# A change to a kernel

A Trainium2 kernel in raw Bass. Each change is traced through the code before it is run; then its result is given, and at the end why.

## The inputs

From the reference program:

~~~python
kernel_name = 'mk_conv_seq_d1_conv_nhwc768_a81cee'
_drawn_inputs = setup_inputs
def setup_inputs(seed: int = 0):
    np.random.seed(seed)
    _w = jnp.asarray
    def _rec_inputs():
        import jax
        import jax.numpy as jnp
        _gk = jax.random.key(seed)
        x = -4.65e-05 + 0.9999 * jax.random.normal(jax.random.fold_in(_gk, 1), (4, 128, 128, 768), jnp.float32)
        return x
    x = _rec_inputs()
    def _L0_conv_setup():
        import jax, jax.numpy as jnp
        import numpy as np
        B, H, W, C = (4, 128, 128, 768)
        NUM_BLOCKS = 8
        BLOCK = C // NUM_BLOCKS
        HSF = 1
        SCALE = 0.02
        LAMBD = 0.01
        HARD_FRAC = 1.0
        def softshrink(v, lambd):
            return jnp.where(v > lambd, v - lambd, jnp.where(v < -lambd, v + lambd, 0.0))
        key = jax.random.key(seed)
        ks = jax.random.split(key, 5)
        return {'x': jax.random.normal(ks[0], (B, H, W, C), dtype=jnp.float32), 'w1': SCALE * jax.random.normal(ks[1], (2, NUM_BLOCKS, BLOCK, BLOCK * HSF), dtype=jnp.float32), 'b1': SCALE * jax.random.normal(ks[2], (2, NUM_BLOCKS, BLOCK * HSF), dtype=jnp.float32), 'w2': SCALE * jax.random.normal(ks[3], (2, NUM_BLOCKS, BLOCK * HSF, BLOCK), dtype=jnp.float32), 'b2': SCALE * jax.random.normal(ks[4], (2, NUM_BLOCKS, BLOCK), dtype=jnp.float32)}
    _L0_conv_all = _L0_conv_setup()
    _L0_conv_in = {k: v for k, v in _L0_conv_all.items() if k in ('w1', 'b1', 'w2', 'b2', )}
    del _L0_conv_all
    return {
        "x": x,
        "L0_conv_w1": _L0_conv_in["w1"],
        "L0_conv_b1": _L0_conv_in["b1"],
        "L0_conv_w2": _L0_conv_in["w2"],
        "L0_conv_b2": _L0_conv_in["b2"],
    }
def setup_inputs(seed=0):
    import zlib
    import numpy as np
    out = dict(_drawn_inputs(seed))
    spreads = {}
    factors = {'L0_conv_b1': 8.0}
    for name, (base, spread) in spreads.items():
        noise = np.random.default_rng([zlib.crc32(name.encode()), seed]).standard_normal(out[name].shape)
        drawn = base * np.exp(spread * noise) if base else spread * noise
        out[name] = jnp.asarray(drawn.astype(out[name].dtype))
    for name, factor in factors.items():
        out[name] = (out[name] * factor).astype(out[name].dtype)
    return out
~~~

## The kernel

This version passes the check below. Parts that the changes do not touch are left out, as marked.

~~~python
from contextlib import ExitStack
import concourse.bass as bass
from concourse import mybir
ACT = mybir.ActivationFunctionType
ALU = mybir.AluOpType
F32 = mybir.dt.float32
F32R = mybir.dt.float32r
B, H, W, C = 4, 128, 128, 768
NB = 8
CB = C // NB
LAMBD = 0.01
HC = H // 2 + 1
HS = H // 2 - 1
HALF = 64
KW = W // 2 + 1
PAIRS = 2
STEPS = B * NB // PAIRS
BIG = 128
SMALL = 2 * CB - BIG
CUT = BIG - CB
CG = 4
LINE_SIZES = [CG] * 22 + [3, 2, 2, 1]
LINE_GROUPS = [(sum(LINE_SIZES[:i]), n) for i, n in enumerate(LINE_SIZES)]
NG = len(LINE_GROUPS)
assert sum(LINE_SIZES) == CB and NG % 2 == 0
RING = 5
# ... lines 27 to 42 stand in the diff
NU = len(GROUP_PAIRS)
EDGES = 1
PARTS = [(u, h) for u in range(NU) for h in range(-(-len(GROUP_PAIRS[u]) // 2))]
NP = len(PARTS)
LATE = 12
FOLD_ROWS = 10
FOLDS = -(-HALF // FOLD_ROWS)
# ... lines 50 to 55 stand in the diff
PIECES = HALF // LOAD_ROWS
STORES = 2 * len(STORE_AFTER)
COLS = {}
_at = 0
for _name, _n in (("fwd_w", W), ("fwd_w_odd", W), ("fwd_h", H), ("inv_h", H), ("inv_w_even", W), ("inv_w_odd", W),
                  ("merge_even", H), ("merge_odd", H)):
    COLS[_name] = (_at, _at + _n)
    _at += _n
TABLE = _at
FWD = 2 * W
MIX = {}
_at = 0
for _name, _n in (("w1_small_small", 2 * SMALL), ("w1_big", 2 * CB), ("w2_big", 2 * CB), ("w1_small_big", BIG),
                  ("w2_small", 2 * CB), ("b1", 2), ("b2", 2 * CB)):
    MIX[_name] = (_at, _at + _n)
    _at += _n
MIXED = _at
# ... lines 73 to 116 left out
def mixing_layout(w1, b1, w2, b2):
    import numpy as np
    w1, b1, w2, b2 = (np.asarray(a, dtype=np.float32) for a in (w1, b1, w2, b2))
    out = np.zeros((NB, 128, MIXED), np.float32)
    def part(name):
        a, b = MIX[name]
        return out[:, :, a:b]
    for name, w in (("w1_big", w1), ("w2_big", w2)):
# ... lines 125 to 127 left out
    for lo in (0, SMALL):
        rows = slice(lo, lo + SMALL)
        o = part("w1_small_big")
        o[:, rows, 0:CB], o[:, rows, CB:] = w1[1][:, CUT:], w1[0][:, CUT:, 0:CUT]
        o = part("w2_small")
        o[:, rows, 0:CB], o[:, rows, CB:] = w2[1][:, CUT:], w2[0][:, CUT:]
        part("w1_small_small")[:, rows, rows] = w1[0][:, CUT:, CUT:]
        part("b1")[:, rows, 1] = b1[1][:, CUT:]
# ... lines 136 to 138 left out
def build(nc, x, mix, table, out):
    with ExitStack() as ctx:
        def sb(name, shape, dt=F32):
# ... lines 142 to 168 stand in the diff
        cleared = sem("cleared")
        x_loaded = [[sem(f"x_loaded{p}_{i}") for i in range(PIECES)] for p in range(PAIRS)]
# ... lines 171 to 180 left out
        line_done = sem("line_done")
        line_act = sem("line_act")
        line_dve = sem("line_dve")
# ... lines 184 to 202 left out
        shrunk = sem("shrunk")
        merge_done = sem("merge_done")
# ... lines 205 to 227 stand in the diff
        Z_BANK, BIG_BANK, SMALL_BANK, OUT_BANK = 0, 1, 3, 4
        E_BANK = OUT_BANK + 1
        ROW0_BANK = 4
        def line_bank(stage, g):
            return (g + ROW0_BANK + 1) % 8 if stage == 0 else g % 8
        def row_bank(g):
# ... lines 234 to 249 stand in the diff
            c, n = LINE_GROUPS[g]
            return ring[g % RING][:, 0:n, 0:127], xs[p][:, 1:128, c:c + n].rearrange("p h c -> p c h")
        def pack_moves(g, a=0, b=128):
            c, n = LINE_GROUPS[g]
            return ring[g % RING][:, 0:n, a:b], ydg[:, a:b, c:c + n].rearrange("p k c -> p c k")
        def spectrum(kw):
            if kw in (0, KW - 1):
                return yedge, (0 if kw == 0 else 2)
            return ydg, 2 * kw
        def evens(u):
            return [a for a, _ in GROUP_PAIRS[u]]
        def odds(u):
            return [b for _, b in GROUP_PAIRS[u] if b is not None]
# ... lines 263 to 276 left out
        def out_banks(u, h):
            bank = OUT_BANK + 2 * out_set(u, h)
            return slice(bank, bank + 2)
        def set_before(u, h):
            return max([part_at(*o) for o in PARTS[:part_at(u, h) - 1] if out_set(*o) == out_set(u, h)], default=0)
        def small_rows(u):
            return BIG if odds(u) else SMALL
        def odd_rows(g):
            return max(HG * g, 1), min(HG * g + HG, H // 2)
        def mirror(t, a, b):
            return t[:, H - a:H - b:-1, :]
        with nc.Block() as block:
            @block.sync
            def _(sp):
                sp.dma_start(tab[:, 0:FWD], table[:, 0:FWD]).then_inc(fwd_loaded, 16)
                def load_x(n, b, p):
                    src = x[bass.ds(b, 1), :, :, bass.ds(n * CB, CB)].rearrange("o h w c -> (o w) h c")
                    for i in range(PIECES):
                        a, e = i * LOAD_ROWS, (i + 1) * LOAD_ROWS
                        for lo, hi in ((a, e + (e == HALF)), (H + 1 - e, H + 1 - max(a, 1))):
                            sp.dma_start(xs[p][:, lo:hi, :], src[:, lo:hi, :]).then_inc(x_loaded[p][i], 16)
                def load_weights(n):
                    sp.dma_start(wts[:], mix[bass.ds(n, 1)].rearrange("o p c -> (o p) c")).then_inc(weights_loaded, 16)
                load_x(0, 0, 0)
                sp.dma_start(tab[:, FWD:TABLE], table[:, FWD:TABLE]).then_inc(table_loaded, 16)
                load_weights(0)
                load_x(0, 1, 1)
                def step(t, last):
                    for p in range(PAIRS):
                        q = t * PAIRS + p
                        if p == PAIRS - 1 and not last:
                            sp.wait_ge(shrunk, NP * q + NP)
                            load_weights((q + 1) // B)
                        b = q % B
                        dst = out[bass.ds(b, 1), :, :, bass.ds(q // B * CB, CB)].rearrange("o h w c -> (o w) h c")
# ... lines 312 to 318 stand in the diff
                            a = e
                        sp.wait_ge(stored[p], (t + 1) * 16 * STORES)
                        if not last:
                            load_x((q + PAIRS) // B, (q + PAIRS) % B, p)
                with sp.Fori(0, STEPS - 1) as t:
                    step(t, False)
                step(STEPS - 1, True)
            @block.tensor
# ... lines 327 to 332 stand in the diff
                    for g in range(NG):
                        bank = line_bank(0, g)
# ... lines 335 to 341 stand in the diff
                        pe.wait_ge(line_pack_sems[who], PACKED_A[who] * q + upto(packer_a, g, who))
                        for j in range(LINE_GROUPS[g][1]):
                            o = ps[:, bank, j * 128:(j + 1) * 128]
                            slot = ring[g % RING][:, j, :]
                            pe.matmul(o[0:HALF], slot[:, 0:HALF], mat("fwd_w"), start=True, stop=True)
                            mm = pe.matmul(o[HALF:127], slot[:, HALF:127], mat("fwd_w_odd"), start=True, stop=True)
                        mm.then_inc(line_done, 1)
# ... lines 349 to 355 stand in the diff
                            pe.wait_ge(tail_packed, RING * q + g + 1)
                        for j in range(LINE_GROUPS[g][1]):
# ... lines 358 to 366 stand in the diff
                    if h == 0 and u in (1, 2):
                        pe.wait_ge(zbig_ready, NP * q + part_at(u - 1, 0))
# ... lines 369 to 373 left out
                    for k, kw in enumerate([a for a, _ in pairs] + [b for _, b in pairs if b is not None]):
                        t, s = spectrum(kw)
                        mm = pe.matmul(ps[:, z_bank(u, h), k * H:(k + 1) * H],
                                       t[:, s:s + 2, :].rearrange("p k c -> p (k c)")[:, 0:BIG], mat("fwd_h"),
                                       start=True, stop=True)
                    mm.then_inc(zbig_done, 1)
                def fwd_small(q, u):
                    if u > 1:
                        pe.wait_ge(zbig_ready, NP * q + last_part(u))
                    for k, pair in enumerate(GROUP_PAIRS[u]):
                        for i, kw in enumerate(pair):
                            if kw is not None:
                                t, s = spectrum(kw)
                                mm = pe.matmul(ps[i * SMALL:(i + 1) * SMALL, z_bank(u, "small"), k * H:(k + 1) * H],
                                               t[:, s + 1, CUT:CB], mat("fwd_h"), start=True, stop=True)
                    mm.then_inc(zsmall_done, 1)
                def mix1_whole(q, u):
# ... lines 391 to 394 left out
                    n = len(evens(u)) * H
                    for i in range(halves(u)):
                        cols = slice(i * n, (i + 1) * n)
                        o = ps[:, BIG_BANK + i, 0:n]
                        pe.matmul(o, w1_parts(w1lo)[1], zhi[:, cols], start=True, stop=False)
# ... lines 400 to 404 left out
                    for i in range(halves(u)):
                        cols = slice(i * n, (i + 1) * n)
                        mm = pe.matmul(ps[:, BIG_BANK + i, 0:n], w1_parts(w1hi)[1], zlo[:, cols], start=False, stop=False)
                    mm.then_inc(split_read, 1)
                    r = small_rows(u)
                    o = ps[0:r, SMALL_BANK, 0:n]
                    hi, lo = (w1_parts(w)[0][0:r, 0:r] for w in (w1hi, w1lo))
# ... lines 412 to 415 left out
                def mix1_columns(q, u):
                    n = len(evens(u)) * H
                    for i in range(halves(u)):
                        mm = pe.matmul(ps[i * SMALL:(i + 1) * SMALL, SMALL_BANK, 0:n],
                                       mix_part("w1_big")[:, BIG:2 * CB], zbig[u % 2][:, i * n:(i + 1) * n],
                                       start=False, stop=True)
                    mm.then_inc(small_mixed, 1)
                def mix1_rows(q, u):
                    n = len(evens(u)) * H
                    hi, lo = w1_parts(w1hi)[2], w1_parts(w1lo)[2]
                    zh, zl = zsmall_hi[u % 2], zsmall_lo[u % 2]
                    for w, z, stop in ((lo, zh, False), (hi, zh, False), (hi, zl, True)):
                        for i in range(halves(u)):
                            half = slice(i * SMALL, (i + 1) * SMALL)
                            mm = pe.matmul(ps[:, BIG_BANK + i, 0:n], w[half], z[half, 0:n], start=False, stop=stop)
                    mm.then_inc(big_mixed, 1)
                def mix2_outputs(u, h):
                    for k in range(len(part_pairs(u, h))):
                        for i in range(halves(u)):
                            yield (ps[:, out_banks(u, h).start + i, k * 2 * CB:(k + 1) * 2 * CB], 2 * h + k, i, k == 0)
                def mix2_whole(q, u):
                    pe.wait_ge(hbig_ready, NU * q + u + 1)
                    n = len(evens(u))
                    for h in range(-(-n // 2)):
                        if set_before(u, h):
                            pe.wait_ge(bias_done, NP * q + set_before(u, h))
                        for o, pair, i, first in mix2_outputs(u, h):
                            k = i * n + pair
                            mm = pe.matmul(o, hbig[:, k * H:(k + 1) * H], mix_part("w2_big"),
                                           start=first, stop=False, skip_group_check=True)
                    mm.then_inc(hbig_read, 1)
                def mix2_rows(q, u):
                    pe.wait_ge(hsmall_ready, NU * q + u + 1)
                    for h in range(-(-len(evens(u)) // 2)):
                        for o, pair, i, _ in mix2_outputs(u, h):
                            half = slice(i * SMALL, (i + 1) * SMALL)
                            mm = pe.matmul(o, hsmall[half, pair * H:(pair + 1) * H], mix_part("w2_small")[half],
                                           start=False, stop=True, skip_group_check=True)
                        mm.then_inc(mix2_done, 1)
                def merge(q):
                    pe.wait_ge(shrunk, NP * q + part_at(EDGES, 0))
                    pe.wait_ge(bias_done, NP * q + part_at(NU - 3, 0))
                    o = ps[:, E_BANK, 0:2 * CB].rearrange("p (k c) -> p k c", k=2)
                    pe.matmul(o, mat("merge_even"), edge[:, :, 0:CB], start=True, stop=False)
                    pe.matmul(o, mat("merge_odd"), edge[:, :, CB:2 * CB], start=False, stop=True).then_inc(merge_done, 1)
                def keep_warm(q, n):
# ... lines 462 to 490 stand in the diff
                    for p in range(PAIRS):
# ... lines 492 to 498 stand in the diff
                            if it == 1 and p == 0:
                                pe.wait_ge(signs_set, t + 1)
# ... lines 501 to 524 left out
                        inverse_lines(q)
                        first_rows(q)
                        for g in range(1, NF):
                            rows(q, g)
            @block.scalar
            def _(act):
                def pack_lines(q, p, g):
                    if g >= RING:
                        act.wait_ge(line_done, lines_before(q, 0, g - RING) + 1)
                    act.copy(*line_pack_moves(p, g)).then_inc(line_packed_act, 1)
# ... lines 535 to 551 stand in the diff
                    act.wait_ge(row0_copied, q + 1)
                    act.dma_start(ydg[127:128, :, :], row0[:]).then_inc(row0_moved, 16)
                    act.dma_start(yedge[127:128, 0:4:2, :],
                                  row0[0:2]).then_inc(row0_moved, 16)
                def early_pack(q, g):
                    act.wait_ge(shrunk, NP * q + last_part(NU - 3))
# ... lines 558 to 563 stand in the diff
                    dst = zbig[u % 2][:, 0:m * n].rearrange("p (i n) -> p i n", i=m)[:, :, 2 * h * H:2 * h * H + k]
                    act.copy(dst, ps[:, z_bank(u, h), 0:m * k].rearrange("p (i n) -> p i n", i=m)).then_inc(zbig_ready, 1)
                def round_big(q, u):
# ... lines 567 to 569 left out
                    n = halves(u) * len(evens(u)) * H
                    act.copy(zhi[:, 0:n], zbig[u % 2][:, 0:n]).then_inc(zhi_ready, 1)
                def round_small(q, u):
# ... lines 573 to 575 left out
                    n, r = len(GROUP_PAIRS[u]) * H, small_rows(u)
                    act.copy(zsmall_hi[u % 2][0:r, 0:n],
                             ps[0:r, z_bank(u, "small"), 0:n]).then_inc(zsmall_hi_ready, 1)
                def relu(q, u):
                    n, r, m = len(evens(u)) * H, small_rows(u), halves(u)
# ... lines 581 to 584 left out
                    act.activation(hbig[:, 0:m * n].rearrange("p (i n) -> p i n", i=m),
                                   ps[:, BIG_BANK:BIG_BANK + m, 0:n], ACT.Relu, bias=b1[:, 0:1]).then_inc(hbig_ready, 1)
# ... lines 587 to 589 left out
                    act.activation(hsmall[0:r, 0:n], ps[0:r, SMALL_BANK, 0:n], ACT.Relu,
                                   bias=b1[0:r, 1:2]).then_inc(hsmall_ready, 1)
                def step(t, last):
# ... lines 593 to 599 stand in the diff
                            w = wts[CB:BIG, a:b].rearrange("p (i c) -> p i c", i=2)[:, :, 0:CB]
                            act.mul(w, w, -1.0)
                            a = MIX["w1_small_big"][0]
                            w = wts[:, a:a + 2 * BIG].rearrange("p (i c) -> p i c", i=2)[:, :, 0:CB]
# ... lines 604 to 610 stand in the diff
                                for h in range(2):
                                    if (it, h) in PARTS:
# ... lines 613 to 621 left out
                        act.copy(ydg[:, 0:2, :].rearrange("p k c -> p (k c)"),
                                 ps[:, E_BANK, 0:2 * CB]).then_inc(merged, 1)
                        for g in range(2, RING):
# ... lines 625 to 631 stand in the diff
                            for g in range(RING):
                                pack_lines(q + 1, 1 - p, g)
                act.wait_ge(cleared, 1)
# ... lines 635 to 640 stand in the diff
            @block.vector
            def _(dve):
                def fold(q, p, i):
                    a, b = fold_rows(i)
                    xp, xm = xs[p][:, a:b, :], mirror(xs[p], a, b)
                    if i == FOLDS - 1:
                        edges = xs[p][:, 0:HALF + 1:HALF, :]
                        dve.tensor_tensor(edges, edges, edges, ALU.add)
                    dve.tensor_tensor(xp, xp, xm, ALU.add).then_inc(pair_sums, 1)
                    dve.wait_ge(pair_sums, FOLDS * q + i + 1)
                    dve.scalar_tensor_tensor(xm, xm, -2.0, xp, ALU.mult, ALU.add).then_inc(pairs_folded, 1)
                def pack_lines(q, p, g):
                    dve.wait_ge(line_done, lines_before(q, 0, g - RING) + 1)
                    dve.tensor_copy(*line_pack_moves(p, g)).then_inc(line_packed_dve, 1)
# ... lines 655 to 682 stand in the diff
                    n = halves(u) * len(evens(u)) * H
                    dve.tensor_tensor(zlo[:, 0:n], zbig[u % 2][:, 0:n], zhi[:, 0:n], ALU.subtract).then_inc(zlo_ready, 1)
                    n, r = len(GROUP_PAIRS[u]) * H, small_rows(u)
                    dve.wait_ge(zsmall_hi_ready, NU * q + u + 1)
                    dve.tensor_tensor(zsmall_lo[u % 2][0:r, 0:n], ps[0:r, z_bank(u, "small"), 0:n],
                                      zsmall_hi[u % 2][0:r, 0:n], ALU.subtract).then_inc(zsmall_ready, 1)
                def shrink(q, u, h):
                    pairs, m = part_pairs(u, h), halves(u)
                    ne, at = len(pairs), part_at(u, h)
                    n = m * ne * 2 * CB
                    v, c = biased[at % 2][:, 0:n], clamped[:, 0:n]
                    def parts(t):
                        return t.rearrange("p (i k c) -> p i k c", i=m, c=2 * CB)
                    d = ps[:, out_banks(u, h), 0:ne * 2 * CB][:, 0:m].rearrange("p i (k c) -> p i k c", c=2 * CB)
                    b2 = mix_part("b2").rearrange("p (i k c) -> p i k c", i=1, k=1).broadcast_to([128, m, ne, 2 * CB])
                    dve.wait_ge(mix2_done, NP * q + at)
# ... lines 699 to 705 stand in the diff
                    dve.wait_ge(clamp_done, NP * q + at)
                    first = 0
                    if (u, h) == (EDGES, 0):
                        dve.tensor_tensor(edge[:], parts(v)[:, :, 0, :], parts(c)[:, :, 0, :], ALU.subtract)
                        first = 1
                    lo = 2 * pairs[first][0]
                    dst = ydg[:, lo:lo + 2 * m * (ne - first), :].rearrange("p (k i r) c -> p i k (r c)", i=m, r=2)
                    dve.tensor_tensor(dst, parts(v)[:, :, first:ne, :], parts(c)[:, :, first:ne, :],
                                      ALU.subtract).then_inc(shrunk, 1)
                def add_halves(q, p, g):
                    a, b = odd_rows(g)
                    xm = mirror(xs[p], a, b)
                    u, v = (ps[:, row_bank(g) + i, 0:HG * CB].rearrange("p (h c) -> p h c", c=CB) for i in (0, 1))
# ... lines 719 to 738 stand in the diff
                        dve.wait_ge(x_loaded[p][piece], times * 32)
                def fold_in(q, t, p, it):
                    for i in FOLD_IN[it]:
# ... lines 742 to 748 stand in the diff
                    remainder(q, 0)
                    remainder(q, 1)
                def step(t, last):
                    for p in range(PAIRS):
                        q = t * PAIRS + p
                        fold_next = not (last and p == PAIRS - 1)
# ... lines 755 to 763 left out
                                fold_in(q, t, p, it)
                        dve.wait_ge(merged, q + 1)
# ... lines 766 to 802 stand in the diff
    import numpy as np
    import concourse.bacc as bacc
# ... lines 805 to 809 left out
    args = [nc.dram_tensor(f"in_{name}", a.shape, mybir.dt.from_np(a.dtype), kind="ExternalInput").ap()
            for name, a in arrays.items()]
    out = nc.dram_tensor("out", (B, H, W, C), F32, kind="ExternalOutput").ap()
# ... lines 813 to 815 left out
~~~

## The check

Each version is built for the chip and then run in the instruction-level simulator with its race detector on. The run must end, and the outputs must be finite and agree with the reference within bounds. A version can fail by a data race, a semaphore race, a deadlock, NaN or inf, wrong values, a read of memory that it has not written, or a refusal by the build. The simulator fills memory that was never written with NaN and refuses most reads of bytes that still belong to an earlier tile.

## Change 1, to the kernel above

~~~diff
--- before.py
+++ after.py
@@ -27,16 +27,19 @@
 def packer_a(g):
     return "act" if g < RING + 2 or g % 3 == 2 else "dve"
 def packer_h(g):
-    return "act" if g < RING or g % 3 == 2 else "dve"
-def mover(stage, g):
-    if stage == 0 and g < 4:
+    if g < RING or g in (10, 16, 22):
         return "act"
-    return "dve" if g % 2 else "act"
+    return "dve" if g % 2 else "pool"
+def mover(g):
+    return "dve" if g >= 4 and g % 2 else "act"
 def upto(owner, g, who):
     return sum(owner(i) == who for i in range(g + 1))
 PACKED_A = {who: upto(packer_a, NG - 1, who) for who in ("act", "dve")}
-PACKED_H = {who: upto(packer_h, NG - 1, who) for who in ("act", "dve")}
-MOVED = {who: [upto(lambda g, s=s: mover(s, g), NG - 1, who) for s in (0, 1)] for who in ("act", "dve")}
+PACKED_H = {who: upto(packer_h, NG - 1, who) for who in ("act", "dve", "pool")}
+MOVED = {who: upto(mover, NG - 1, who) for who in ("act", "dve")}
+UNITS = [(g, g + 1) for g in range(0, 22, 2)] + [(g,) for g in range(22, NG)]
+NUNITS = len(UNITS)
+UNIT_OF = {g: i for i, unit in enumerate(UNITS) for g in unit}
 GROUP_PAIRS = ([[(6, 7), (8, 9), (10, 11), (12, 13)], [(0, 64), (14, 15), (16, 17), (18, 19)]]
                + [[(k + i, k + i + 1) for i in range(0, 8, 2)] for k in range(20, 60, 8)]
                + [[(60, 61), (62, 63)], [(2, 3), (4, 5)], [(1, None)]])
@@ -50,6 +53,10 @@
 FOLD_IN = {1: (0, 1, 2), 2: (3,), 3: (4,), 4: (5,), 5: (6,)}
 HG = 5
 NF = HC // HG
+PLAIN = 4
+HEAD = HG * PLAIN
+TAIL = H - HEAD
+POOL_MINUS = (5, 7, 9, 11)
 FIRST_LINES = 22
 STORE_AFTER = (1, 3, 5, 7, 9, 11, 12)
 LOAD_ROWS = 16
@@ -142,27 +149,43 @@
             return ctx.enter_context(nc.sbuf_tensor(name, shape, dt))
         def sem(name):
             return ctx.enter_context(nc.semaphore(name))
+        def base():
+            return -(-nc.sbuf_base // 32) * 32
+        def over(name, shape, dt, at, words):
+            return nc.alloc_sbuf_tensor_at(name, shape, dt, offset=at + 4 * words)
+        area = base()
+        sb("area", [128, TAIL * CB])
+        ylo = over("ylo", [128, TAIL, CB], F32R, area, 0)
+        ucopy = over("ucopy", [128, TAIL, CB], F32, area, 0)
+        zbig = [over(f"zbig{j}", [128, 8 * H], F32, area, 8 * H * j) for j in range(2)]
+        zhi = over("zhi", [128, 8 * H], F32R, area, 16 * H)
+        zlo = over("zlo", [128, 8 * H], F32R, area, 24 * H)
+        zsmall_hi = [over(f"zsmall_hi{j}", [128, 4 * H], F32R, area, (32 + 4 * j) * H) for j in range(2)]
+        zsmall_lo = [over(f"zsmall_lo{j}", [128, 4 * H], F32R, area, (40 + 4 * j) * H) for j in range(2)]
+        hbig = over("hbig", [128, 8 * H], F32, area, 48 * H)
+        hsmall = over("hsmall", [128, 4 * H], F32, area, 56 * H)
+        biased = [over(f"biased{j}", [128, 8 * CB], F32, area, 60 * H + 8 * CB * j) for j in range(2)]
+        clamped = over("clamped", [128, 8 * CB], F32, area, 60 * H + 16 * CB)
+        edge = over("edge", [128, 2, 2 * CB], F32, area, 60 * H + 24 * CB)
+        assert 60 * H + 28 * CB == TAIL * CB
+        tab_at = base()
         tab = sb("tab", [128, TABLE])
+        odd_lo = over("odd_lo", [128, W], F32R, tab_at, COLS["inv_w_odd"][0])
+        odd_hi = sb("odd_hi", [128, W], F32R)
+        even_hi = sb("even_hi", [128, W], F32R)
+        even_lo = sb("even_lo", [128, W], F32R)
         xs = [sb(f"x{p}", [W, H, CB]) for p in range(PAIRS)]
+        y_at = base()
         ydg = sb("ydg", [128, 128, CB])
+        yhi = over("yhi", [128, 128, CB], F32R, y_at, 0)
         yedge = sb("yedge", [128, 4, CB])
         row0 = sb("row0", [128, CB])
+        turn = sb("turn", [1, 1])
+        ring = [sb(f"ring{j}", [128, CG, 128]) for j in range(RING)]
+        w1hi = sb("w1hi", [128, 3 * BIG], F32R)
+        wts_at = base()
         wts = sb("wts", [128, MIXED])
-        zbig = [sb(f"zbig{j}", [128, 8 * H]) for j in range(2)]
-        zhi = sb("zhi", [128, 8 * H], F32R)
-        zlo = sb("zlo", [128, 8 * H], F32R)
-        zsmall_hi = [sb(f"zsmall_hi{j}", [128, 4 * H], F32R) for j in range(2)]
-        zsmall_lo = [sb(f"zsmall_lo{j}", [128, 4 * H], F32R) for j in range(2)]
-        w1hi = sb("w1hi", [128, 3 * BIG], F32R)
-        w1lo = sb("w1lo", [128, 3 * BIG], F32R)
-        hbig = sb("hbig", [128, 8 * H])
-        hsmall = sb("hsmall", [128, 4 * H])
-        shrink_or_v = sb("shrink_or_v", [128, 3 * 4 * 2 * CB])
-        biased = [shrink_or_v[:, j * 8 * CB:(j + 1) * 8 * CB] for j in range(2)]
-        clamped = shrink_or_v[:, 16 * CB:24 * CB]
-        ucopy = [shrink_or_v[:, j * HG * CB:(j + 1) * HG * CB].rearrange("p (h c) -> p h c", c=CB) for j in range(4)]
-        edge = sb("edge", [128, 2, 2 * CB])
-        ring = [sb(f"ring{j}", [128, CG, 128]) for j in range(RING)]
+        w1lo = over("w1lo", [128, MIXED], F32R, wts_at, 0)
         ps = ctx.enter_context(nc.psum_tensor("ps", [128, 8, 512], F32))
         fwd_loaded = sem("fwd_loaded")
         table_loaded = sem("table_loaded")
@@ -205,23 +228,32 @@
         merged = sem("merged")
         packed_act = sem("packed_act")
         packed_dve = sem("packed_dve")
+        line_seen = sem("line_seen")
+        packed_pool = sem("packed_pool")
         tail_packed = sem("tail_packed")
         u_done = sem("u_done")
         v_done = sem("v_done")
         uv_ready = sem("uv_ready")
-        plus_ready = sem("plus_ready")
-        y_ready = sem("y_ready")
+        y_plus = sem("y_plus")
+        batch_ready = [sem(f"batch_ready{i}") for i in range(len(STORE_AFTER))]
+        inv_hi_ready = sem("inv_hi_ready")
+        inv_lo_ready = sem("inv_lo_ready")
+        head_moved = sem("head_moved")
+        hi_moved = sem("hi_moved")
+        lo_moved = sem("lo_moved")
         line_pack_sems = {"act": line_packed_act, "dve": line_packed_dve}
-        pack_sems = {"act": packed_act, "dve": packed_dve}
+        pack_sems = {"act": packed_act, "dve": packed_dve, "pool": packed_pool}
         line_sems = {"act": line_act, "dve": line_dve}
         def mat(name):
             a, b = COLS[name]
             return tab[:, a:b]
         def w1_parts(t):
+            if t is w1lo:
+                return tuple(t[:, a:a + BIG] for a in (MIX[n][0] for n in ("w1_small_small", "w1_big", "w1_small_big")))
             return t[:, 0:BIG], t[:, BIG:2 * BIG], t[:, 2 * BIG:3 * BIG]
         def w1_sources():
             a, b = MIX["w1_small_small"][0], MIX["w1_small_big"][0]
-            return (wts[:, a:a + 2 * BIG], slice(0, 2 * BIG)), (wts[:, b:b + BIG], slice(2 * BIG, 3 * BIG))
+            return ((slice(a, a + 2 * BIG), slice(0, 2 * BIG)), (slice(b, b + BIG), slice(2 * BIG, 3 * BIG)))
         def mix_part(name):
             a, b = MIX[name]
             return wts[:, a:b]
@@ -234,16 +266,33 @@
             return 2 * ((g + 1) % 4)
         def lines_before(q, stage, g):
             return 2 * NG * q + stage * NG + g
-        def moved_count(q, stage, g, who):
-            return sum(MOVED[who]) * q + (MOVED[who][0] if stage else 0) + upto(lambda i: mover(stage, i), g, who)
-        def wait_moved(engine, q, stage, g):
-            who = mover(stage, g)
-            engine.wait_ge(line_sems[who], moved_count(q, stage, g, who))
-        def line_moves(stage, g):
+        def moved_count(q, g, who):
+            return MOVED[who] * q + upto(mover, g, who)
+        def wait_moved(engine, q, g):
+            who = mover(g)
+            engine.wait_ge(line_sems[who], moved_count(q, g, who))
+        def batch_of(g):
+            return next(i for i, last in enumerate(STORE_AFTER) if g <= last)
+        def batch_part(g):
+            return 2 if g == NF - 1 else 1
+        def wait_batch(engine, q, g):
+            engine.wait_ge(batch_ready[batch_of(g)], 2 * q + 4)
+        def wait_unit(engine, q, g):
+            engine.wait_ge(head_moved, NUNITS * q + UNIT_OF[g] + 1)
+            engine.wait_ge(lo_moved, NUNITS * q + UNIT_OF[g] + 1)
+        def line_moves(g):
             c, n = LINE_GROUPS[g]
-            rows = 127 if stage == 0 else 128
-            return (ydg[0:rows, :, c:c + n],
-                    ps[0:rows, line_bank(stage, g), 0:n * 128].rearrange("p (c k) -> p k c", c=n))
+            return (ydg[0:127, :, c:c + n],
+                    ps[0:127, line_bank(0, g), 0:n * 128].rearrange("p (c k) -> p k c", c=n))
+        def unit_parts(i):
+            unit = UNITS[i]
+            c, n = LINE_GROUPS[unit[0]]
+            bank, n = line_bank(1, unit[0]), n * len(unit)
+            d = ps[:, bank:bank + len(unit), 0:n * 128 // len(unit)].rearrange("p b (c k) -> p k (b c)", k=128)
+            return slice(c, c + n), d[:, 0:HEAD], d[:, HEAD:H]
+        def ucopy_of(g):
+            a, b = odd_rows(g)
+            return ydg[:, a:b, :] if g < PLAIN else ucopy[:, a - HEAD:b - HEAD, :]
         def fold_rows(i):
             return max(FOLD_ROWS * i, 1), min(FOLD_ROWS * i + FOLD_ROWS, HALF)
         def line_pack_moves(p, g):
@@ -312,7 +361,7 @@
                         a = 0
                         for g in STORE_AFTER:
                             e = HG * (g + 1)
-                            sp.wait_ge(y_ready, NF * q + NF + g + 1)
+                            wait_batch(sp, q, g)
                             sp.dma_start(dst[:, a:e, :], xs[p][:, a:e, :]).then_inc(stored[p], 16)
                             lo, hi = H - min(e, H // 2) + 1, H - max(a, 1) + 1
                             sp.dma_start(dst[:, lo:hi, :], xs[p][:, lo:hi, :]).then_inc(stored[p], 16)
@@ -327,6 +376,7 @@
             def _(pe):
                 def forward_lines(q, p):
                     pe.wait_ge(uv_ready, NF * q + NF - 3)
+                    pe.wait_ge(y_plus, NF * q + PLAIN)
                     pe.wait_ge(pairs_folded, FOLDS * (q + 1))
                     pe.matmul(ps[:, ROW0_BANK, 0:CB], mat("fwd_w"), xs[p][:, 0, :],
                               start=True, stop=True).then_inc(row0_done, 1)
@@ -335,7 +385,7 @@
                         if g == 7:
                             pe.wait_ge(row0_copied, q + 1)
                         elif g > 7:
-                            wait_moved(pe, q, 0, g - 8)
+                            wait_moved(pe, q, g - 8)
                         elif g % 2:
                             pe.wait_ge(uv_ready, NF * q + NF - 3 + (g + 1) // 2)
                         who = packer_a(g)
@@ -349,7 +399,7 @@
                 def inverse_lines(q):
                     for g in range(NG):
                         if g >= 8:
-                            wait_moved(pe, q, 1, g - 8)
+                            wait_unit(pe, q, g - 8)
                         who = packer_h(g)
                         pe.wait_ge(pack_sems[who], PACKED_H[who] * q + upto(packer_h, g, who))
                         if g < RING:
@@ -358,9 +408,9 @@
                             mm = pe.matmul(ps[:, line_bank(1, g), j * 128:(j + 1) * 128], ring[g % RING][:, j, :],
                                            mat("inv_h"), start=True, stop=True)
                         mm.then_inc(line_done, 1)
-                def lines_moved(q, stage, g=NG - 1):
+                def lines_moved(q):
                     for who in ("act", "dve"):
-                        pe.wait_ge(line_sems[who], moved_count(q, stage, g, who))
+                        pe.wait_ge(line_sems[who], moved_count(q, NG - 1, who))
                 def fwd_big(q, u, h):
                     if u == EDGES and h == 0:
                         pe.wait_ge(edges_copied, q + 1)
@@ -462,29 +512,35 @@
                     pe.wait_ge(zsmall_ready, NU * q + NU)
                     for i in range(n):
                         pe.matmul(ps[:, Z_BANK, 0:H], mat("inv_h"), mat("fwd_h"), start=True, stop=True)
+                def split_rows(o, hi, lo, a, b, cols):
+                    yh, yl = yhi[:, a:b, cols], ylo[:, a - HEAD:b - HEAD, cols]
+                    pe.matmul(o, lo, yh, start=True, stop=False)
+                    pe.matmul(o, hi, yh, start=False, stop=False)
+                    return pe.matmul(o, hi, yl, start=False, stop=True)
+                def odd_part(q, g, cols):
+                    a, b = odd_rows(g)
+                    o = ps[:, row_bank(g) + 1, 0:(b - a) * CB].rearrange("p (h c) -> p h c", c=CB)[:, :, cols]
+                    return split_rows(o, odd_hi[:], odd_lo[:], HC + a - 1, HC + b - 1, cols)
+                def even_part(q, g, cols):
+                    o = ps[:, row_bank(g), 0:HG * CB].rearrange("p (h c) -> p h c", c=CB)[:, :, cols]
+                    a, b = HG * g, HG * g + HG
+                    if g < PLAIN:
+                        return pe.matmul(o, mat("inv_w_even"), ydg[:, a:b, cols], start=True, stop=True)
+                    return split_rows(o, even_hi[:], even_lo[:], a, b, cols)
                 def rows(q, g):
-                    bank = row_bank(g)
                     if g >= 4:
                         pe.wait_ge(uv_ready, NF * q + NF + g - 3)
-                    a, b = odd_rows(g)
-                    pe.matmul(ps[:, bank + 1, 0:(b - a) * CB], mat("inv_w_odd"),
-                              ydg[:, HC + a - 1:HC + b - 1, :].rearrange("p h c -> p (h c)"),
-                              start=True, stop=True).then_inc(v_done, 1)
-                    pe.matmul(ps[:, bank, 0:HG * CB], mat("inv_w_even"),
-                              ydg[:, HG * g:HG * g + HG, :].rearrange("p h c -> p (h c)"),
-                              start=True, stop=True).then_inc(u_done, 1)
+                    odd_part(q, g, slice(0, CB)).then_inc(v_done, 1)
+                    even_part(q, g, slice(0, CB)).then_inc(u_done, 1)
                 def first_rows(q):
-                    a, b = odd_rows(0)
                     c = LINE_GROUPS[FIRST_LINES][0]
-                    v, u = (ps[:, row_bank(0) + i, 0:n * CB].rearrange("p (h c) -> p h c", c=CB)
-                            for i, n in ((1, b - a), (0, HG)))
-                    yv, yu = ydg[:, HC + a - 1:HC + b - 1, :], ydg[:, 0:HG, :]
-                    lines_moved(q, 1, FIRST_LINES - 1)
-                    pe.matmul(v[:, :, 0:c], mat("inv_w_odd"), yv[:, :, 0:c], start=True, stop=True)
-                    pe.matmul(u[:, :, 0:c], mat("inv_w_even"), yu[:, :, 0:c], start=True, stop=True)
-                    lines_moved(q, 1)
-                    pe.matmul(v[:, :, c:CB], mat("inv_w_odd"), yv[:, :, c:CB], start=True, stop=True).then_inc(v_done, 1)
-                    pe.matmul(u[:, :, c:CB], mat("inv_w_even"), yu[:, :, c:CB], start=True, stop=True).then_inc(u_done, 1)
+                    wait_unit(pe, q, FIRST_LINES - 1)
+                    pe.wait_ge(inv_lo_ready, 1)
+                    odd_part(q, 0, slice(0, c))
+                    even_part(q, 0, slice(0, c))
+                    wait_unit(pe, q, NG - 1)
+                    odd_part(q, 0, slice(c, CB)).then_inc(v_done, 1)
+                    even_part(q, 0, slice(c, CB)).then_inc(u_done, 1)
                 pe.wait_ge(fwd_loaded, 16)
                 pe.wait_ge(cleared, 1)
                 with pe.Fori(0, STEPS) as t:
@@ -492,7 +548,7 @@
                         q = t * PAIRS + p
                         forward_lines(q, p)
                         pe.wait_ge(table_loaded, 16)
-                        lines_moved(q, 0)
+                        lines_moved(q)
                         pe.wait_ge(row0_moved, 32 * (q + 1))
                         for it in range(NU):
                             fwd_big(q, it, 0)
@@ -535,17 +591,24 @@
                 def pack(q, g):
                     act.wait_ge(line_done, lines_before(q, 1, g - RING) + 1)
                     act.copy(*pack_moves(g)).then_inc(packed_act, 1)
-                def lines(q, p, stage):
+                def lines(q, p):
                     for g in range(NG):
-                        if mover(stage, g) == "act":
-                            act.wait_ge(line_done, lines_before(q, stage, g) + 1)
-                            act.copy(*line_moves(stage, g)).then_inc(line_act, 1)
-                        n = g + (RING if stage else RING)
-                        if n < NG and (packer_h if stage else packer_a)(n) == "act":
-                            if stage:
-                                pack(q, n)
-                            else:
-                                pack_lines(q, p, n)
+                        if mover(g) == "act":
+                            act.wait_ge(line_done, lines_before(q, 0, g) + 1)
+                            act.copy(*line_moves(g)).then_inc(line_act, 1)
+                        n = g + RING
+                        if n < NG and packer_a(n) == "act":
+                            pack_lines(q, p, n)
+                def inverse_lines(q):
+                    for g in range(NG):
+                        n = g + RING
+                        if n < NG and packer_h(n) == "act":
+                            pack(q, n)
+                        if g == UNITS[UNIT_OF[g]][-1]:
+                            cols, head, tail = unit_parts(UNIT_OF[g])
+                            act.wait_ge(line_done, lines_before(q, 1, g) + 1)
+                            act.copy(ydg[:, 0:HEAD, cols], head).then_inc(head_moved, 1)
+                            act.copy(yhi[:, HEAD:H, cols], tail).then_inc(hi_moved, 1)
                 def move_row0(q):
                     act.wait_ge(row0_done, q + 1)
                     act.copy(row0[:], ps[:, ROW0_BANK, 0:CB]).then_inc(row0_copied, 1)
@@ -558,6 +621,9 @@
                     act.copy(*pack_moves(g, LATE, 128)).then_inc(packed_act, 1)
                 def copy_big(q, u, h):
                     act.wait_ge(zbig_done, NP * q + part_at(u, h))
+                    if u == 0 and h == 0:
+                        act.wait_ge(y_plus, NF * q + NF)
+                        wait_batch(act, q - 1, POOL_MINUS[-1])
                     if u >= 2:
                         act.wait_ge(big_mixed, NU * q + u - 1)
                     k, n, m = len(part_pairs(u, h)) * H, len(evens(u)) * H, halves(u)
@@ -593,7 +659,7 @@
                     for p in range(PAIRS):
                         q = t * PAIRS + p
                         move_row0(q)
-                        lines(q, p, 0)
+                        lines(q, p)
                         if p == 0:
                             act.wait_ge(weights_loaded, (t + 1) * 16)
                             a, b = MIX["w1_big"][0], MIX["w2_big"][1]
@@ -604,7 +670,7 @@
                             act.mul(w, w, -1.0).then_inc(signs_set, 1)
                             act.wait_ge(signs_set, t + 1)
                             for w, to in w1_sources():
-                                mm = act.copy(w1hi[:, to], w)
+                                mm = act.copy(w1hi[:, to], wts[:, w])
                             mm.then_inc(w1hi_ready, 1)
                         for it in range(NU + 1):
                             if it < NU:
@@ -625,7 +691,7 @@
                             early_pack(q, g)
                         act.wait_ge(merged, q + 1)
                         act.wait_ge(shrunk, NP * q + NP)
-                        lines(q, p, 1)
+                        inverse_lines(q)
                         if not (last and p == PAIRS - 1):
                             act.wait_ge(pairs_folded, FOLDS * (q + 2))
                             act.wait_ge(line_done, lines_before(q + 1, 0, 0))
@@ -635,6 +701,9 @@
                 act.wait_ge(pairs_folded, FOLDS)
                 for g in range(RING):
                     pack_lines(0, 0, g)
+                act.wait_ge(table_loaded, 16)
+                act.copy(odd_hi[:], mat("inv_w_odd"))
+                act.copy(even_hi[:], mat("inv_w_even")).then_inc(inv_hi_ready, 1)
                 with act.Fori(0, STEPS - 1) as t:
                     step(t, False)
                 step(STEPS - 1, True)
@@ -655,28 +724,33 @@
                 def pack(q, g):
                     dve.wait_ge(line_done, lines_before(q, 1, g - RING) + 1)
                     dve.tensor_copy(*pack_moves(g)).then_inc(packed_dve, 1)
-                def lines(q, p, stage):
+                def lines(q, p):
                     for g in range(NG):
-                        if mover(stage, g) == "dve":
-                            dve.wait_ge(line_done, lines_before(q, stage, g) + 1)
-                            dve.tensor_copy(*line_moves(stage, g)).then_inc(line_dve, 1)
-                        if stage == 0:
-                            n = g + RING
-                            if n < NG and packer_a(n) == "dve":
-                                pack_lines(q, p, n)
-                        else:
-                            n = g + RING
-                            if n < NG and packer_h(n) == "dve":
-                                pack(q, n)
+                        if mover(g) == "dve":
+                            dve.wait_ge(line_done, lines_before(q, 0, g) + 1)
+                            dve.tensor_copy(*line_moves(g)).then_inc(line_dve, 1)
+                        n = g + RING
+                        if n < NG and packer_a(n) == "dve":
+                            pack_lines(q, p, n)
+                def inverse_lines(q):
+                    for g in range(NG):
+                        n = g + RING
+                        if n < NG and packer_h(n) == "dve":
+                            pack(q, n)
+                        if g == UNITS[UNIT_OF[g]][-1]:
+                            cols, _, tail = unit_parts(UNIT_OF[g])
+                            dve.wait_ge(hi_moved, NUNITS * q + UNIT_OF[g] + 1)
+                            dve.tensor_tensor(ylo[:, :, cols], tail, yhi[:, HEAD:H, cols],
+                                              ALU.subtract).then_inc(lo_moved, 1)
                 def copy_edges(q):
                     for who in ("act", "dve"):
-                        dve.wait_ge(line_sems[who], moved_count(q, 0, NG - 1, who))
+                        dve.wait_ge(line_sems[who], moved_count(q, NG - 1, who))
                     dve.tensor_copy(yedge[0:HALF, 0:4:2, :], ydg[0:HALF, 0:2, :])
                     dve.tensor_copy(yedge[HALF:127, 1:4:2, :], ydg[HALF:127, 0:2, :]).then_inc(edges_copied, 1)
                 def split_weights(t):
                     dve.wait_ge(w1hi_ready, t + 1)
                     for w, to in w1_sources():
-                        mm = dve.tensor_tensor(w1lo[:, to], w, w1hi[:, to], ALU.subtract)
+                        mm = dve.tensor_tensor(w1lo[:, w], wts[:, w], w1hi[:, to], ALU.subtract)
                     mm.then_inc(w1lo_ready, 1)
                 def remainder(q, u):
                     dve.wait_ge(zhi_ready, NU * q + u + 1)
@@ -699,7 +773,7 @@
                     if at > 1:
                         dve.wait_ge(shrunk, NP * q + at - 1)
                     else:
-                        dve.wait_ge(y_ready, NF * q + NF)
+                        dve.wait_ge(y_plus, NF * q + NF)
                     dve.tensor_tensor(parts(v), d, b2, ALU.add).then_inc(bias_done, 1)
                     dve.wait_ge(bias_done, NP * q + at)
                     dve.tensor_scalar(c, v, LAMBD, -LAMBD, ALU.min, ALU.max).then_inc(clamp_done, 1)
@@ -719,20 +793,18 @@
                     dve.wait_ge(v_done, NF * q + g + 1)
                     dve.scalar_tensor_tensor(xm, xm, 0.5, v[:, 0:b - a, :], ALU.mult, ALU.add)
                     dve.wait_ge(u_done, NF * q + g + 1)
-                    if g >= 4:
-                        dve.wait_ge(y_ready, NF * q + NF + g - 3)
                     lo = a - HG * g
                     for h in (0, HALF):
                         if HG * g <= h < HG * g + HG:
                             dve.scalar_tensor_tensor(xs[p][:, h, :], xs[p][:, h, :], 0.5, u[:, h - HG * g, :],
                                                      ALU.mult, ALU.add)
-                    dve.scalar_tensor_tensor(ucopy[g % 4][:, 0:b - a, :], xs[p][:, a:b, :], 0.5, u[:, lo:lo + b - a, :],
+                    dve.scalar_tensor_tensor(ucopy_of(g), xs[p][:, a:b, :], 0.5, u[:, lo:lo + b - a, :],
                                              ALU.mult, ALU.add).then_inc(uv_ready, 1)
                 def subtract(q, p, g):
                     a, b = odd_rows(g)
                     xm = mirror(xs[p], a, b)
-                    dve.wait_ge(plus_ready, NF * q + g + 1)
-                    dve.tensor_tensor(xm, ucopy[g % 4][:, 0:b - a, :], xm, ALU.subtract).then_inc(y_ready, 1)
+                    dve.wait_ge(y_plus, NF * q + NF + g + 1)
+                    dve.tensor_tensor(xm, ucopy_of(g), xm, ALU.subtract).then_inc(batch_ready[batch_of(g)], batch_part(g))
                 def wait_loaded(p, times, i):
                     a, b = fold_rows(i)
                     for piece in range(a // LOAD_ROWS, (b - 1) // LOAD_ROWS + 1):
@@ -742,7 +814,7 @@
                         wait_loaded(1 - p, t + 1 + p, i)
                         fold(q + 1, 1 - p, i)
                 def to_mixing(q, t, p):
-                    lines(q, p, 0)
+                    lines(q, p)
                     copy_edges(q)
                     if p == 0:
                         split_weights(t)
@@ -766,37 +838,62 @@
                         dve.wait_ge(shrunk, NP * q + NP)
                         for g in range(RING):
                             dve.tensor_copy(*pack_moves(g, 0, LATE)).then_inc(tail_packed, 1)
-                        lines(q, p, 1)
+                        inverse_lines(q)
                         for g in range(NF + 2):
                             if g < NF:
                                 add_halves(q, p, g)
-                            if g >= 2:
+                            if g >= 2 and g - 2 not in POOL_MINUS:
                                 subtract(q, p, g - 2)
                         if fold_next:
                             to_mixing(q + 1, t + p, 1 - p)
                 dve.memset(yedge[:], 0.0).then_inc(cleared, 1)
                 dve.memset(clamped[0:1, 0:1], 0.0).then_inc(uv_ready, NF)
-                dve.memset(clamped[0:1, 1:2], 0.0).then_inc(y_ready, NF)
+                dve.memset(clamped[0:1, 1:2], 0.0).then_inc(y_plus, NF)
+                for i, ready in enumerate(batch_ready):
+                    dve.memset(clamped[0:1, 2 + i:3 + i], 0.0).then_inc(ready, 2)
                 dve.wait_ge(uv_ready, NF)
-                dve.wait_ge(y_ready, NF)
+                dve.wait_ge(y_plus, NF)
+                for ready in batch_ready:
+                    dve.wait_ge(ready, 2)
                 dve.wait_ge(cleared, 1)
                 for i in range(FOLDS):
                     wait_loaded(0, 1, i)
                     fold(0, 0, i)
                 to_mixing(0, 0, 0)
+                dve.wait_ge(inv_hi_ready, 1)
+                dve.tensor_tensor(odd_lo[:], mat("inv_w_odd"), odd_hi[:], ALU.subtract)
+                dve.tensor_tensor(even_lo[:], mat("inv_w_even"), even_hi[:], ALU.subtract).then_inc(inv_lo_ready, 1)
                 with dve.Fori(0, STEPS - 1) as t:
                     step(t, False)
                 step(STEPS - 1, True)
             @block.gpsimd
             def _(pool):
+                def pack(q, g):
+                    pool.wait_ge(line_done, lines_before(q, 1, g - RING) + 1)
+                    pool.tensor_tensor(turn[:], turn[:], turn[:], ALU.mult).then_inc(line_seen, 1)
+                    pool.wait_ge(line_seen, 1)
+                    pool.tensor_copy(*pack_moves(g)).then_inc(packed_pool, 1)
+                def add(q, p, g):
+                    a, b = odd_rows(g)
+                    pool.wait_ge(uv_ready, NF * q + NF + g + 1)
+                    pool.tensor_tensor(xs[p][:, a:b, :], ucopy_of(g), mirror(xs[p], a, b), ALU.add).then_inc(y_plus, 1)
+                def subtract(q, p, g):
+                    a, b = odd_rows(g)
+                    xm = mirror(xs[p], a, b)
+                    pool.wait_ge(y_plus, NF * q + NF + g + 1)
+                    pool.tensor_tensor(xm, ucopy_of(g), xm, ALU.subtract).then_inc(batch_ready[batch_of(g)], 1)
                 def step(t):
                     for p in range(PAIRS):
                         q = t * PAIRS + p
+                        for g in range(RING, NG):
+                            if packer_h(g) == "pool":
+                                pack(q, g)
                         for g in range(NF):
-                            a, b = odd_rows(g)
-                            pool.wait_ge(uv_ready, NF * q + NF + g + 1)
-                            pool.tensor_tensor(xs[p][:, a:b, :], ucopy[g % 4][:, 0:b - a, :], mirror(xs[p], a, b),
-                                               ALU.add).then_inc(plus_ready, 1)
+                            add(q, p, g)
+                            if g in POOL_MINUS:
+                                subtract(q, p, g)
+                pool.memset(turn[:], 0.0).then_inc(line_seen, 1)
+                pool.wait_ge(line_seen, 1)
                 with pool.Fori(0, STEPS) as t:
                     step(t)
 def kernel(x, L0_conv_w1, L0_conv_b1, L0_conv_w2, L0_conv_b2):
~~~

### Trace

1. Hunks in order.
- Helpers: `packer_h` gains "pool", `mover` loses its stage, and `UNITS` is 11 pairs plus 4 singles, so 15.
- Constants: `PLAIN=4`, `HEAD=20`, `TAIL=108`, `POOL_MINUS`.
- SBUF: `area` holds overlays (`ylo`, `ucopy`, mixing buffers). `odd_lo` lies in `tab`, `yhi` in `ydg`, `w1lo` in `wts`. `turn` is new.
- Semaphores: `line_seen`, `packed_pool`, `y_plus`, seven `batch_ready`, `inv_*`, `head_moved`, `hi_moved`, `lo_moved`. `y_ready` and `plus_ready` go.
- SP: stores wait on batches.
- PE: inverse lines wait on units, and rows use hi/lo products.
- ACT and DVE: new `inverse_lines`, table split, in-place weight split.
- Pool: packs, adds, four subtractions.

2. Space in bytes: area 41472, tab 4096, three tables 1536, xs 98304, ydg 49152, yedge 1536, row0 384, turn 32 padded, ring 10240, w1hi 1536, wts 4128 padded. The sum is 212416. The Trainium skill's SBUF page gives about 208 KiB usable, 212992. The removed tensors were 43008 and their replacements 43040, so growth is 32 bytes. It fits, unless the unseen base exceeds 576 bytes.

3. Do the overlays fill `area` exactly? `edge` ends at 60·128+28·96=10368=108·96. `ylo` therefore covers every mixing buffer. Before DVE writes `ylo`, it executes `dve.wait_ge(merged, q + 1)` and `dve.wait_ge(shrunk, NP * q + NP)`. The first covers PE's read of `edge`; the second covers `hbig`, `hsmall` and the z buffers through `mix2_done`. That overwrite is ordered.

4. Can `ucopy` destroy `ylo` early? Group g of `ucopy` writes rows a-20 to b-20, which only even part g reads. For g=4 these are rows 0..4, for g=12 rows 40..43. `dve.wait_ge(u_done, NF * q + g + 1)` comes first. Odd parts read from row 45 upward. For g below 4 the copy goes to `ydg[:, a:b, :]`, after the same wait. No clash.

5. Does the next trip overwrite a live `ucopy`?
- `ydg` moves follow PE's `pe.wait_ge(y_plus, NF * q + PLAIN)`: initial 13 plus 13(q-1)+4 is exactly that, so adds 0..3 are past. The DVE subtractions 0..3 precede the add of group 9 that `uv_ready` demands.
- `zbig[0]` overlays groups 4 to 6. ACT waits `y_plus` NF*q+NF and batch 5 at 2(q-1)+4. At q=0 that is 2, the initial value. Pool subtracts 5, 7 and 9 before 11.
- `zsmall_hi[0]` begins at word 4096 while group 12 ends at 4224. DVE's subtraction of group 12 precedes its own line moves, which PE awaits in `lines_moved`. Ordered too.

6. Batch counts: {0,1} gets 1+1 from DVE, {4,5} gets one from each engine, {12} gets 2. The initial 2 makes q=0 wait for 4 and q=31 for 66. Could a later DVE increment stand in for a missing Pool one? The next DVE subtraction waits `y_plus` of the next q, whose add follows the Pool subtraction in its FIFO. Counts hold.

7. Inverse lines, first trips. DVE packs 5 after line 0; Pool packs 6 after line 1; DVE packs 7; Pool packs 8. PE line 8 waits unit 0, which needs lines 0 and 1. ACT packs 10 after line 5, then moves unit 2. Last: ACT packs 22 after line 17, Pool packs 24 after line 19, and DVE packs 25 after line 20. Line 25 needs unit 8, groups 16 and 17. No cycle, and the pack totals of 8, 11 and 7 make 26.

8. Unit views: banks g and g+1 with g even stay within 8. Four channels at stride 128 merge with bank stride 512, so eight channels are legal. DVE subtracts one PSUM input and one SBUF input, allowed. PE reuses a bank only after both `head_moved` and `lo_moved`, and `lo_moved` follows ACT's `hi_moved`.

9. `split_rows` uses start only on the first of three products over the same columns. `first_rows` then starts columns 88..95, clearing bits of a finished group; data remain, as the PSUM page says. Tables: `inv_hi_ready`, then in-place `odd_lo`, then PE's `inv_lo_ready`. `inv_w_odd` has no other printed reader.

10. `w1lo` over `wts`: offsets 0..255 and the `w1_small_big` block are replaced after `w1hi_ready`. `mix1_columns` reads `w1_big` columns 128..191, at offsets 256..319, untouched. Every step reloads the weights. Values hold.

11. Do Pool packs see finished `ydg`? Line 1 requires `tail_packed`, which DVE raises after `merged` and `shrunk`. Yes.

12. The added `turn` operation: `pool.tensor_tensor(turn[:], turn[:], turn[:], ALU.mult).then_inc(line_seen, 1)`, then `pool.wait_ge(line_seen, 1)`. The memset already raised `line_seen` to 1, and that was awaited. What does the loop wait then prove? Nothing: for g=6 the value is at least 1 before the multiply completes. The next multiply, for g=8, waits only `line_done` of line 3, which does not depend on pack 6. It reads and rewrites `turn`, which the g=6 multiply wrote. A middle trip, 12 to 14, waits line 9, which needs pack 8 but not 12. Within one q, no exact count reaches the preceding multiply.

13. Does same-engine order close it? `turn` is one partition, so one Q7 core serves both multiplies, and a copy stands between them. The GPSIMD page warns explicitly about different cores; strict FIFO per core would make the value right, and it is 0 anyway. A checker that accepts only semaphore completion still sees an unordered write then read. The printed code awaits its own engine elsewhere: `dve.wait_ge(pair_sums, FOLDS * q + i + 1)`, and `copy_edges` awaiting DVE's own `line_dve`. Whether the detector exempts one Pool core is not printed. This stays open.

14. Pool add and subtract: subtraction 5 overwrites the mirror that add 5 read, after `pool.wait_ge(y_plus, NF * q + NF + g + 1)`, an exact count. That contrasts with step 12.

15. Weighing: the aliases, counts, banks and arithmetic close. The one access without an effective wait is the repeated in-place `turn`, present from the first q on every schedule. If the detector requires completion on the same engine, a data race is reported there first; if per-core FIFO suffices, the version should pass. The former is somewhat likelier, with a considerable chance of a pass.

Verdict before the run: it fails with a data race (chance of passing: 45 in 100).

### Result

The version failed with a data race.

~~~text
RaceCondition: Single-core race (core 0)
READ(turn) without proper synchronization with prior op WRITE(turn) which is Pool instruction #7, but this READ is only synchronized with Pool instructions through #5.
Prior Instruction I-6428 :  PL TensorTensor wait:S[line_done]>=R[Pool_tmp_6425] out=[dt.float32@turn_set:[[1, 1], [1, 1]]] in=[dt.float32@turn_set:[[1, 1], [1, 1]], dt.float32@turn_set:[[1, 1], [1, 1]]] op=AluOpType.mult  update:S[line_seen]++1
[cut]
~~~

## Trying a fix

Step 12 found it. Pool instruction #7, `I-6428`, is a `turn` multiply after a `line_done` wait; the later read, cut from the message, reaches only #5 because `pool.wait_ge(line_seen, 1)` was met by the memset. The wait must count every multiply so far.

~~~diff
--- before.py
+++ after.py
@@ -872,5 +872,5 @@
                     pool.wait_ge(line_done, lines_before(q, 1, g - RING) + 1)
                     pool.tensor_tensor(turn[:], turn[:], turn[:], ALU.mult).then_inc(line_seen, 1)
-                    pool.wait_ge(line_seen, 1)
+                    pool.wait_ge(line_seen, PACKED_H["pool"] * q + upto(packer_h, g, "pool") + 1)
                     pool.tensor_copy(*pack_moves(g)).then_inc(packed_pool, 1)
                 def add(q, p, g):
~~~

The memset gives 1 and each of the 7 packs per `q` adds 1, so group 6 of the first `q` waits for 2 and the last wait needs 225. Each count is reached by the multiply just issued, so no deadlock arises, and the next multiply follows it. No space changes. The main risk is a hidden fault in the split row products, the overlays or the shared batch counts, none of which the failed run is shown to have reached. Chance of passing: 76 in 100.

The patched version passed the check.

The run confirms the count; the patched version was not run on a chip. The patch cures the race. The cause's "must count every multiply so far" is too strict: only earlier multiplies need counting, before the next one. Thus each copy also waits for its own multiply, which this race does not need. The forecast's "none" is false for the mixing overlays: a multiply after `line_done` comes after `shrunk`, hence after mixing.

## Why change 1 failed

The rule comes from the result: a Pool read of `turn` needs a wait that covers the earlier Pool write, or an explicit drain, since the detector does not take Pool program order for that. Before the change nothing needed it: there was no `turn`, and Pool packed no groups.

A chip would likely be unharmed (not run): `turn` starts at the same partition each time, so one Q7 core does both multiplies, and the Trainium skill's GPSIMD page has a core start its next instruction after finishing its share.

The trace in hindsight. Step 12 decided it, with the 6 to 8 and 12 to 14 dependencies counted rightly. Recounted and agreeing: 212416 and 43008 bytes, 10368 words for `area`, packs 8, 11 and 7, the batch wait of 66, and unit 8 for line 25.

Step 13's doubt, whether one Pool core is exempt, is settled by the message: it is not exempt. The weighing in step 15 rested on that open point. Step 2 left open an unseen base; that the build reached the detector settles that the kernel fits. The pass of the patched version also supports the closings in steps 3 to 11, for the simulator only.

To carry over. When an added instruction rewrites a scratch tile in a loop, count whether its semaphore wait, or another chain of waits, requires the preceding trip's write to have completed; a constant threshold already met by the initial memset orders no trip after another, even on the same Pool engine under this detector.
